# A change to a kernel

A Trainium2 kernel in raw Bass. Each change is traced through the code before it is run; then its result is given, and at the end why.

## The inputs

From the reference program:

~~~python
kernel_name = 'mk_gnn_preln_d4_gnn_r32_599a65'
~~~

The reference program's inputs, by name, type and shape:

~~~text
x: float32 [3125, 128]
src: int32 [50000]
dst: int32 [50000]
edge_attr_16: float32 [50000, 16]
edge_attr_20: float32 [50000, 20]
edge_attr_32: float32 [50000, 32]
edge_weight1: float32 [50000, 1]
L0_gnn_W_node: float32 [128, 128]
L0_gnn_fc1: float32 [32, 128]
L0_gnn_b1: float32 [128]
L0_gnn_fc2: float32 [128, 128]
L0_gnn_b2: float32 [128]
L0_gnn_fc3: float32 [128, 128]
L0_gnn_b3: float32 [128]
L0_gnn_W_sh: float32 [16, 128]
L0_gnn_aW1: float32 [160, 128]
L0_gnn_ab1: float32 [128]
L0_gnn_aW2: float32 [128, 128]
L0_gnn_ab2: float32 [128]
L0_gnn_aW3: float32 [128, 8]
L0_gnn_ab3: float32 [8]
L0_gnn_W_out: float32 [128, 128]
L1_gnn_W_ee: float32 [277, 128]
L1_gnn_b_ee: float32 [128]
L1_gnn_W_res: float32 [128, 128]
L1_gnn_b_res: float32 [128]
L1_gnn_Wq: float32 [3, 128, 384]
L1_gnn_bq: float32 [3, 384]
L1_gnn_Wk: float32 [3, 128, 384]
L1_gnn_bk: float32 [3, 384]
L1_gnn_Wv: float32 [3, 128, 384]
L1_gnn_bv: float32 [3, 384]
L1_gnn_We: float32 [3, 128, 384]
L1_gnn_be: float32 [3, 384]
L1_gnn_Ws: float32 [3, 128, 128]
L1_gnn_bs: float32 [3, 128]
L1_gnn_W_ctr: float32 [256, 128]
L1_gnn_b_ctr: float32 [128]
L2_gnn_W_self0: float32 [128, 128]
L2_gnn_W_neigh0: float32 [128, 128]
L2_gnn_b0: float32 [128]
L2_gnn_W_self1: float32 [128, 128]
L2_gnn_W_neigh1: float32 [128, 128]
L2_gnn_b1: float32 [128]
L3_gnn_W1: float32 [128, 256]
L3_gnn_b1: float32 [256]
L3_gnn_g1: float32 [256]
L3_gnn_be1: float32 [256]
L3_gnn_W2: float32 [256, 256]
L3_gnn_b2: float32 [256]
L3_gnn_g2: float32 [256]
L3_gnn_be2: float32 [256]
L3_gnn_W3: float32 [256, 128]
L3_gnn_b3: float32 [128]
L3_gnn_g3: float32 [128]
L3_gnn_be3: float32 [128]
~~~

## The kernel

This version passes the check below. Parts that the changes do not touch are left out, as marked.

~~~python
from contextlib import ExitStack, contextmanager
import concourse.bass as bass
from concourse import mybir
F32 = mybir.dt.float32
BF16 = mybir.dt.bfloat16
I32 = mybir.dt.int32
I16 = mybir.dt.int16
ALU = mybir.AluOpType
ACT = mybir.ActivationFunctionType
AX = mybir.AxisListType
RMAX = bass.bass_isa.ReduceOp.max
RADD = bass.bass_isa.ReduceOp.add
N, E, D, H = 3125, 50000, 128, 3
EA, SH, GEO, AH = 32, 16, 20, 8
WN = 42
NW = -(-N // WN)
NP = NW * WN
WH = WN * H
T = 6
S = 128 * T
V, HN, TH = 2, WN // 2, T // 2
HS, HW = S // V, HN * H
NV = NW * V
BM, NB = 3 * WN, NW // 3
CE = 512
NCU, NWU = 4, 3
NC = NCU * -(-E // (NCU * CE))
EP = NC * CE
EW = max(EP, E + S) + 256
# ... lines 30 to 32 left out
GQ = max(q for q in range(1, 7) if EW % q == 0)
NCOL, NCH = 450, 7
WC, NWC = 5, 15
CW = WC * WN
GK = GEO + 1
# ... lines 38 to 49 left out
class Steps:
    def __init__(self, sem, names, ahead=0):
        self.sem, self.per, self.ahead = sem, len(names), ahead
        self.at = {n: k + 1 for k, n in enumerate(names)}
    def of(self, turn, name):
        return (turn + self.ahead) * self.per + self.at[name]
    def prime(self, eng):
        eng.sem_inc(self.sem, self.ahead * self.per)
class Kit:
# ... lines 59 to 65 left out
        self.ps = ctx.enter_context(nc.psum_tensor("ps", [128, 8, 512], F32))
    def keep(self, name, shape, dt=F32):
        return self.ctx.enter_context(self.nc.sbuf_tensor(name, shape, dt))
    @contextmanager
    def phase(self, name):
# ... lines 71 to 73 left out
        def sem(what):
            used.append(sems.enter_context(nc.semaphore(f"{name}_{what}")))
            return used[-1]
        with ExitStack() as bufs:
            def sb(what, shape, dt=F32):
                return bufs.enter_context(nc.sbuf_tensor(f"{name}_{what}", shape, dt))
# ... lines 80 to 88 left out
def bc(ap, shape):
    return ap.to_broadcast(shape)
def prepare(k):
    nc, d = k.nc, k.dram
    k.ident = k.keep("ident", [128, 128])
# ... lines 94 to 97 left out
    k.iota_wn = k.keep("iota_wn", [128, WN])
# ... lines 99 to 102 left out
    k.dl = k.keep("dl_all", [128, NW, T])
    k.sd = k.keep("sd_all", [128, NW, 2 * T], I32)
    k.sd_in = k.ctx.enter_context(nc.semaphore("sd_all_in"))
    inside_in = k.ctx.enter_context(nc.semaphore("inside_in"))
# ... lines 107 to 116 left out
        first = sb("first", [128, 128])
# ... lines 118 to 125 left out
        at = sb("at", [128, 2])
# ... lines 127 to 134 left out
        x_in, dst_in, made, spread, pe_sums, dve = (
            sem(n) for n in ("x_in", "dst_in", "made", "spread", "pe_sums", "dve"))
# ... lines 137 to 238 left out
        at = sp.value_load(k.starts[0:1, bass.ds(w, 1)], min_val=0, max_val=E)
        sp.dma_start(k.sd[:, :, :].rearrange("p w c -> p (w c)")[:, bass.ds(w * (2 * TH), 2 * TH)],
                     k.dram["sd"][bass.ds(at, HS), :].rearrange("(p j) s -> p (j s)", j=TH)).then_inc(k.sd_in, 16)
def layer_norm(k, name, src, out, parts=1, relu=False, gain=None, shift=None, add=False, beside=None):
# ... lines 243 to 250 left out
        centred, squared, var_ok, std_ok, rec_ok, scaled, moved, stored, made = (
            sem(n) for n in ("centred", "squared", "var_ok", "std_ok", "rec_ok", "scaled", "moved", "stored", "made"))
# ... lines 253 to 255 left out
        last = gain is None and not add
# ... lines 257 to 378 left out
        rows = sb("rows", [BM, 4, width])
# ... lines 380 to 382 left out
        made, copied = sem("made"), sem("copied")
# ... lines 384 to 386 left out
            base = sb("base", [128, NW, V, TH])
# ... lines 388 to 436 left out
def edge_messages(k, a_all):
    nc, d = k.nc, k.dram
    U, V = NCU, NWU
    with k.phase("em") as (sb, sem, block, hop):
# ... lines 441 to 444 left out
        bias = sb("bias", [128, 4])
# ... lines 446 to 452 left out
        t1, t2, t3, msg = (sb(n, [128, 2, 4, D]) for n in ("t1", "t2", "t3", "msg"))
        w_in, zeroed, made = sem("w_in"), sem("zeroed"), sem("made")
        idx_in, feat_in = ([sem(f"{n}{u}") for u in range(U)] for n in ("idx_in", "feat_in"))
# ... lines 456 to 459 left out
        act_ = Steps(sem("act"), ["H1", "A1", "H2", "A2"], U)
        act_msg = Steps(sem("act_msg"), ["MSG"], U)
        gathered = Steps(sem("gathered"), ["GA"], U)
        dve_ = Steps(sem("dve"), ["A3", "TB", "TG", "TS"], U)
        HB, AB, SCALE, SHB, A3, ADJ = range(6)
        sd = sb("sd", [128, V, 2 * T], I32)
        base = sb("base", [128, 1])
        srcf, dl, near, blk, res, ok1, ok, key0, key = (sb(n, [128, V, T]) for n in
# ... lines 468 to 500 left out
        def _(sp):
            def load(c, u):
                sp.dma_start(idx[:, u, :], edges[bass.ds(c, 1), :, :].rearrange("c p q -> (c p) q")).then_inc(idx_in[u], 16)
                sp.wait_ge(late.sem, late.of(c - U, "SH"))
                sp.dma_start(feat[0:EA, u, :], d["ea32"][bass.ds(c, 1), :, :].rearrange("c p q -> (c p) q")).then_inc(feat_in[u], 16)
                sp.dma_start(feat[EA:EA + SH, u, :], d["sh16"][bass.ds(c, 1), :, :].rearrange("c p q -> (c p) q")).then_inc(feat_in[u], 16)
# ... lines 507 to 510 left out
            def load_window(w, v):
                at = sp.value_load(k.starts[0:1, bass.ds(w * 2, 1)], min_val=0, max_val=E)
                sp.wait_ge(keyed.sem, keyed.of(w - V, "DL"))
# ... lines 514 to 547 left out
        def _(pool):
# ... lines 549 to 555 left out
            with pool.Fori(0, NC // U) as i:
                for u in range(U):
# ... lines 558 to 562 left out
                    for j in range(4):
                        pool.indirect_dma_start(out=gs[:, u, j, :], out_offset=None, in_=d["rows0"],
                                                in_offset=bass.IndirectOffsetOnAxis(ap=idx[:, u, 2 * j:2 * j + 1], axis=0)
                                                ).then_inc(rows_in[u], 16)
                        pool.indirect_dma_start(out=gd[:, u, j, :], out_offset=None, in_=d["rows0d"],
                                                in_offset=bass.IndirectOffsetOnAxis(ap=idx[:, u, 2 * j + 1:2 * j + 2], axis=0)
                                                ).then_inc(rows_in[u], 16)
        @block.tensor
        def _(pe):
# ... lines 572 to 606 left out
            def turn(c, u, i, beside):
                begin(c, u, i)
                finish(c - 1, (u - 1) % U)
                middle(c, u)
                beside()
# ... lines 612 to 631 left out
        def _(act):
# ... lines 633 to 641 left out
            def turn(c, u, i, beside):
                layers(c, u)
                message(c - 1, (u - 1) % U, i if u else i - 1)
                beside()
# ... lines 646 to 661 left out
        def _(dve):
# ... lines 663 to 680 left out
            def turn(c, u, i, beside):
                ends(c, u, i)
                beside()
                finish(c - 1, (u - 1) % U)
# ... lines 685 to 724 left out
def edge_softmax(k, a_all):
    nc, d = k.nc, k.dram
    ns = NC * 4
    with k.phase("es") as (sb, sem, block, hop):
        part, most, total, inv = (sb(n, [128, AH]) for n in ("part", "most", "total", "inv"))
        part2 = sb("part2", [128, AH])
        dst = sb("dst", [128, ns], I32)
        pair = sb("pair", [128, ns, 2])
        dst_in, dst_ok, masked, dve, pooled, exped, out = (sem(n) for n in ("dst_in", "dst_ok", "masked", "dve", "pooled", "exped", "out"))
        flat = a_all[:, :, :, :].rearrange("p c j h -> p (c j) h")
        by_head = a_all[:, :, :, :].rearrange("p c j h -> p h (c j)")
        last = a_all[:, NC - NCU:NC, :, :].rearrange("p c j h -> p c (j h)")
        whole = bc
        @block.sync
        def _(sp):
# ... lines 740 to 744 left out
            sp.dma_start(d["pair"][0:EP, :].rearrange("(c p j) s -> p c (j s)", p=128, j=4),
                         pair[:, :, :].rearrange("p (c j) s -> p c (j s)", j=4)).then_inc(out, 16)
            sp.wait_ge(out, 16)
        @block.gpsimd
        def _(pool):
            pool.affine_select(out=last, in_=last, compare_op=ALU.is_ge, fill=-1e30,
                               base=(E - (NC - NCU) * CE) // 4 - 1, pattern=[[-CE // 4, NCU], [0, 4 * AH]], channel_multiplier=-1).then_inc(masked, 1)
# ... lines 752 to 756 left out
        def _(act):
            act.wait_ge(dve, 2)
            nc.scalar.activation(flat, flat, ACT.Exp).then_inc(exped, 1)
            act.wait_ge(dst_in, 16)
            nc.scalar.activation(pair[:, :, 1], dst[:, :], ACT.Copy).then_inc(dst_ok, 1)
        @block.vector
        def _(v):
            v.wait_ge(masked, 1)
            nc.vector.tensor_reduce(part[:, :], by_head, AX.X, ALU.max).then_inc(dve, 1)
            v.wait_ge(pooled, 1)
            nc.vector.tensor_tensor(flat, flat, whole(most[:, :].unsqueeze(1), [128, ns, AH]), ALU.subtract).then_inc(dve, 1)
            v.wait_ge(exped, 1)
            nc.vector.tensor_reduce(part2[:, :], by_head, AX.X, ALU.add).then_inc(dve, 1)
            v.wait_ge(pooled, 2)
            nc.vector.reciprocal(inv[:, :], total[:, :]).then_inc(dve, 1)
            v.wait_ge(dve, 4)
            nc.vector.tensor_scalar(part[:, :], inv[:, :], 1.0 / AH, None, ALU.mult).then_inc(dve, 1)
            v.wait_ge(dve, 5)
            nc.vector.tensor_tensor(flat, flat, whole(part[:, :].unsqueeze(1), [128, ns, AH]), ALU.mult).then_inc(dve, 1)
            v.wait_ge(dve, 6)
# ... lines 777 to 800 stand in the diff
            with sp.If(sp.value_load(k.fits[0:1, 0:1], min_val=0, max_val=1) == 1):
# ... lines 802 to 901 stand in the diff
        loads = []
        prog = []
        for p, ts in enumerate(terms):
            row = []
            for n, (src, feat) in enumerate(ts):
                w = sb(f"w{p}_{n}", [128, D])
                loads.append((w[:, :], src))
# ... lines 909 to 911 left out
        if bias is not None:
            bt = sb("bt", [128, parts])
            loads.append((bt[:, :], bias))
        w_in, summed, moved, stored = (sem(n) for n in ("w_in", "summed", "moved", "stored"))
        tmp = sb("tmp", [128, 2, NCOL])
        @block.sync
        def _(sp):
            k.clear_old(sp)
            for to, src in loads:
                sp.dma_start(to, src).then_inc(w_in, 16)
# ... lines 922 to 933 left out
        def _(dve):
            dve.wait_ge(w_in, 16 * len(loads))
            for n in range(NCH * parts):
# ... lines 937 to 939 left out
                src = k.ps[:, n % 4, 0:NCOL]
                if bt is None:
                    if add is None:
                        nc.vector.tensor_copy(outT[:, p, cols], src).then_inc(stored, 1)
                    else:
                        nc.vector.tensor_tensor(outT[:, p, cols], add[:, cols], src, ALU.add).then_inc(stored, 1)
# ... lines 946 to 953 left out
def geometry_parts(k, part):
    nc, d = k.nc, k.dram
    rows, size, pieces = GK * GQ, EW // GQ, 4
# ... lines 957 to 1003 left out
def attention_queries(k, l, x, wait_parts=False):
    nc, d = k.nc, k.dram
    U = 3
    with k.phase(f"aq{l}") as (sb, sem, block, hop):
# ... lines 1008 to 1021 left out
        act_ = Steps(sem("act"), [f"QK{h}" for h in range(H)] + ["HI0", "HI1"], U)
        dve_ = Steps(sem("dve"), ["REST0", "REST1", "MID", "LO"], U)
# ... lines 1024 to 1052 left out
        def _(pe):
# ... lines 1054 to 1058 left out
            def first(c):
# ... lines 1060 to 1088 left out
        def _(act):
# ... lines 1090 to 1092 left out
            def queries(c, u):
                act.wait_ge(pe_q, c + 1)
                for h in range(H):
                    nc.scalar.activation(q[:, u, h, :], k.ps[:, h // 2, (h % 2) * CW:(h % 2 + 1) * CW], ACT.Identity,
                                         bias=hb[:, 0, h:h + 1]).then_inc(act_q.sem, 1)
            def keys(c, u, i):
                act.wait_ge(out[u], i * outs + outs)
                for h in range(H):
                    act.wait_ge(pe_both, c * H + h + 1)
                    nc.scalar.activation(qt[:, u, :, :, h, :].rearrange("p w t n -> p t w n"),
                                         k.ps[:, 4 + h, 0:2 * CW].rearrange("p (t w n) -> p t w n", t=2, n=HN),
                                         ACT.Copy).then_inc(act_.sem, 1)
                act.wait_ge(pe_geo, c + 1)
                for n in range(2):
                    nc.scalar.activation(part[:, u, 0, :, heads[n], :].rearrange("p w h n -> p h w n"), geo_bank(n),
                                         ACT.Copy).then_inc(act_.sem, 1)
            queries(0, 0)
            with act.Fori(0, NWC // U - 1) as i:
# ... lines 1111 to 1119 left out
        def _(dve):
            for h in range(H):
                dve.wait_ge(mixed, h + 1)
                nc.vector.tensor_copy(eg[:, h, :], k.ps[:, h, 0:D + GK]).then_inc(mixed_c, 1)
            dve_.prime(dve)
            s = dve_.sem
            with dve.Fori(0, NWC // U) as i:
                for u in range(U):
                    c = U * i + u
                    for n in range(2):
                        dve.wait_ge(act_.sem, act_.of(c, f"HI{n}"))
                        nc.vector.tensor_tensor(rest[:, u, :, heads[n], :].rearrange("p w h n -> p h w n"), geo_bank(n),
                                                part[:, u, 0, :, heads[n], :].rearrange("p w h n -> p h w n"), ALU.subtract
                                                ).then_inc(s, 1)
                    dve.wait_ge(s, dve_.of(c, "REST1"))
                    nc.vector.tensor_copy(part[:, u, 1, :, :, :], rest[:, u, :, :, :]).then_inc(s, 1)
                    dve.wait_ge(s, dve_.of(c, "MID"))
                    nc.vector.tensor_tensor(part[:, u, 2, :, :, :], rest[:, u, :, :, :], part[:, u, 1, :, :, :],
                                            ALU.subtract).then_inc(s, 1)
def attention_windows(k, l):
# ... lines 1140 to 1151 stand in the diff
        y = sb("y", [128, U, T, F])
        sel = sb("sel", [128, U, T, HN], BF16)
        off = sb("off", [128, U, T, H, HN], BF16)
        yT = sb("yT", [D, U, 2, S])
        p = sb("p", [M, U, HS])
        pT = sb("pT", [128, U, TH, M])
# ... lines 1158 to 1164 stand in the diff
        weights_turned = Steps(sem("weights_turned"), ["PT"], U)
        summed = Steps(sem("summed"), ["AG"], U)
        yT_ok = Steps(sem("yT_ok"), ["T0", "T1", "T2"], U)
        pT_ok = Steps(sem("pT_ok"), ["P"], U)
        exped = Steps(sem("exped"), ["E"], U)
# ... lines 1170 to 1186 stand in the diff
                             d["qt"][bass.ds(w, 1), :, :, :].rearrange("w k t n -> (w k) (t n)")).then_inc(in_[u], 16)
                sp.dma_start(qs[:, u, :, :].rearrange("k v n -> k (v n)"),
                             d["qs"][bass.ds(w, 1), :, :].rearrange("w k n -> (w k) n")).then_inc(in_[u], 16)
            def store(w, u):
                sp.wait_ge(ag_ok.sem, ag_ok.of(w, "AG"))
                for v in range(V):
                    sp.dma_start(d["agr"][bass.ds(w, 1), v * HW:(v + 1) * HW, :].rearrange("w k n -> (w k) n"),
                                 agr[64 * v:64 * v + HW, u, :]).then_inc(out[u], 16)
            k.clear_old(sp)
            with sp.If(sp.value_load(k.fits[0:1, 0:1], min_val=0, max_val=1) == 1):
                for u in range(U):
                    load(u, u)
                with sp.Fori(0, NW // U - 1) as i:
                    for u in range(U):
                        w = U * i + u
                        load(w + U, u)
# ... lines 1203 to 1206 left out
                    sp.wait_ge(out[u], 32 * (NW // U + 1))
        @block.gpsimd
        def _(pool):
            with pool.If(pool.value_load(k.fits[0:1, 0:1], min_val=0, max_val=1) == 1):
                with pool.Fori(0, NW // U) as i:
                    for u in range(U):
# ... lines 1213 to 1223 stand in the diff
            def turn_features(w, u, i):
                pe.wait_ge(rows_in[u], (i + 1) * 16 * T + rows_base[u])
                pe.wait_ge(ready.sem, ready.of(w, "DX"))
                for n in range(3):
                    pe.wait_ge(yT_ok.sem, yT_ok.of(w - 1, f"T{n}"))
                    for q in range(4):
                        what, j = divmod(4 * n + q, T)
                        m = nc.tensor.transpose(k.ps[:, n, q * 128:(q + 1) * 128],
                                                y[:, u, j, what * D:(what + 1) * D], k.ident[:, :])
# ... lines 1233 to 1241 stand in the diff
                pe.wait_ge(ready.sem, ready.of(w, "OFF"))
                for j in range(TH):
                    for v in range(V):
                        nc.tensor.matmul(rows_(v)[:, j * 128:(j + 1) * 128],
                                         off[:, u, v * TH + j, :, :].rearrange("p h n -> p (h n)"), k.far[:, :],
                                         start=False, stop=False)
                pe.wait_ge(yT_ok.sem, yT_ok.of(w, "T2"))
                for t in range(2):
                    for v in range(V):
                        m = nc.tensor.matmul(rows_(v), qt[:, u, v, t, :], yT[:, u, t, v * HS:(v + 1) * HS],
                                             start=False, stop=t == 1)
                m.then_inc(scored.sem, 1)
            def turn_weights(w, u, i):
                pe.wait_ge(exped.sem, exped.of(w, "E"))
                pe.wait_ge(pT_ok.sem, pT_ok.of(w - 1, "P"))
                for j in range(TH):
                    m = nc.tensor.transpose(k.ps[:, TURN, j * M:(j + 1) * M], p[:, u, j * 128:(j + 1) * 128], k.ident[0:M, 0:M])
                m.then_inc(weights_turned.sem, 1)
            def sums(w, u, i):
                pe.wait_ge(pT_ok.sem, pT_ok.of(w, "P"))
                pe.wait_ge(ag_ok.sem, ag_ok.of(w - 1, "AG"))
                for j in range(TH):
                    for v in range(V):
# ... lines 1265 to 1288 stand in the diff
        def _(act):
            def copy_features(w, u, i):
                for n in range(3):
                    act.wait_ge(turned.sem, turned.of(w, f"T{n}"))
                    act.sem_inc(hop["act"], 1)
                    act.wait_ge(scored.sem, scored.of(w - U, "S"))
                    nc.scalar.activation(yT[:, u, :, :].rearrange("p t s -> p (t s)")[:, n * 512:(n + 1) * 512], k.ps[:, n, :],
                                         ACT.Copy).then_inc(yT_ok.sem, 1)
            def exponentials(w, u, i):
# ... lines 1298 to 1304 stand in the diff
                act.sem_inc(hop["act"], 1)
                act.wait_ge(summed.sem, summed.of(w - U, "AG"))
                nc.scalar.activation(pT[:, u, :, :].rearrange("p j m -> p (j m)"), k.ps[:, TURN, 0:TH * M], ACT.Copy).then_inc(pT_ok.sem, 1)
            def copy_sums(w, u, i):
                act.wait_ge(summed.sem, summed.of(w, "AG"))
                act.sem_inc(hop["act"], 1)
                act.wait_ge(out[u], (i + 1) * 32)
# ... lines 1312 to 1336 stand in the diff
        def _(dve):
            def weigh(w, u, i):
# ... lines 1339 to 1345 stand in the diff
                nc.vector.tensor_tensor(sel[:, u, :, :], bc(k.iota_wn[:, 0:HN].unsqueeze(1), [128, T, HN]),
                                        bc(k.dl[:, bass.ds(w, 1), :].rearrange("p w t -> p (w t)").unsqueeze(2), [128, T, HN]),
                                        ALU.is_equal).then_inc(s, 1)
                dve.wait_ge(s, ready.of(w, "SEL"))
                nc.vector.tensor_scalar(off[:, u, :, :, :], bc(sel[:, u, :, :].unsqueeze(2), [128, T, H, HN]), -1.0, None,
                                        ALU.add).then_inc(s, 1)
# ... lines 1352 to 1358 stand in the diff
                s = soft.sem
                dve.wait_ge(exped.sem, exped.of(w, "E"))
# ... lines 1361 to 1384 stand in the diff
    nc, d = k.nc, k.dram
    U = 3
    with k.phase(f"ao{l}") as (sb, sem, block, hop):
        wv = sb("wv", [D, H * D])
        we = sb("we", [D, H * D])
        w_eeT = sb("w_eeT", [D, 2 * D + GK + 1])
# ... lines 1391 to 1394 left out
        bias = sb("bias", [D, 1])
        ex = sb("ex", [D, H * D])
        eg = sb("eg", [GK, H * D])
# ... lines 1398 to 1401 left out
        ax, ad = (sb(n, [D, U, WC * V, H, HN]) for n in ("ax", "ad"))
        ag = sb("ag", [GK, U, WC * V, H, HN])
# ... lines 1404 to 1406 left out
        turned = Steps(sem("turned"), ["T0", "T1"], U)
        pe_ = Steps(sem("pe"), ["OUT"], U)
        act_ = Steps(sem("act"), ["AX0", "AD0", "AG0", "AX1", "AD1", "AG1"], U)
        dve_ = Steps(sem("dve"), ["OWN", "Y", "OUT"] + (["RELU"] if l else []), U)
# ... lines 1411 to 1415 left out
        def _(sp):
            k.clear_old(sp)
            for to, src in loads:
                sp.dma_start(to, src).then_inc(w_in, 16)
            sp.dma_start(has[:, :], d["deg"].partition_broadcast(128)).then_inc(deg_in, 16)
            with sp.Fori(0, NWC // U) as i:
                for u in range(U):
                    c = U * i + u
                    sp.wait_ge(pe_.sem, pe_.of(c - U, "OUT"))
# ... lines 1425 to 1532 left out
def attention_layers(k):
    nc, d = k.nc, k.dram
    with ExitStack() as l1:
# ... lines 1536 to 1552 left out
        dense(k, "ctr", k.xT[:, :].unsqueeze(1), [[(d["W_ctr"][0:D, :], h0[:, 0, :]), (d["W_ctr"][D:2 * D, :], x[:, 0, :])]],
              bias=d["b_ctr"], add=k.xT[:, :])
# ... lines 1555 to 1584 left out
def aggregate(k, name, h, out, scale, parts=1, loops=False, bias=None):
# ... lines 1586 to 1589 left out
    with k.phase(name) as (sb, sem, block, hop):
# ... lines 1591 to 1594 left out
        scaled, turned, hi_ok, rest_ok, mid_ok, lo_ok, summed, added, times_ok, stored = (
# ... lines 1596 to 1603 left out
        def windows(c):
            return min(AW, NW - c * AW)
# ... lines 1606 to 1656 left out
        def _(dve):
            with dve.If(dve.value_load(k.fits[0:1, 0:1], min_val=0, max_val=1) == 1):
# ... lines 1659 to 1684 left out
                for n, (c, p) in enumerate(chunks):
# ... lines 1686 to 1688 left out
                    sums = k.ps[:, 2 + n % 4, 0:size]
# ... lines 1690 to 1705 left out
def adjacency_layers(k):
    nc, d = k.nc, k.dram
    x3 = k.xT[:, :].unsqueeze(1)
    with ExitStack() as both:
# ... lines 1710 to 1712 left out
        with ExitStack() as l2:
            h, sums, h1 = (l2.enter_context(nc.sbuf_tensor(f"l2_{n}", [128, 1, NP], F32)) for n in ("h", "sums", "h1"))
# ... lines 1715 to 1719 left out
        with ExitStack() as l3:
            a, b = (l3.enter_context(nc.sbuf_tensor(f"l3_{n}", [128, 2, NP], F32)) for n in ("a", "b"))
            col = l3.enter_context(nc.sbuf_tensor("l3_col", [128, 10], F32))
            with k.phase("l3w") as (sb, sem, block, hop):
                w_in = sem("w_in")
                at = 0
# ... lines 1726 to 1747 left out
def general_sums(k, name, out, rows=None, weights=None, deg=None, h=None, scale=None, parts=1, loops=False, bias=None):
    nc, d = k.nc, k.dram
    with k.phase(name) as (sb, sem, block, hop):
        sd = sb("sd", [128, 2 * T], I32)
        pair = sb("pair", [128, T, 2])
        row = sb("row", [128, T, parts * D])
        bases = sb("bases", [128, NW])
        dl = sb("dl", [128, T])
        sel = sb("sel", [128, T, WN])
        wsel = sb("wsel", [128, T, WN])
# ... lines 1758 to 1761 left out
        bias_in, idx_in, made, table_ok, scaled, turned, copied, node_out, deg_in, ended = (sem(n) for n in (
            "bias_in", "idx_in", "made", "table_ok", "scaled", "turned", "copied", "node_out", "deg_in", "ended"))
        rows_in = k.general_rows.pop() if rows is None else None
        pe_ = Steps(sem("pe"), ["SUM"], 1)
        dve_ = Steps(sem("dve"), ["DL", "SEL", "WSEL", "ADD"] + (["DEG"] if deg is not None else []), 1)
        loaded = 16 * (1 + (weights is not None) + (rows is not None))
        last = dve_.per - 1
# ... lines 1769 to 1790 left out
                    sp.wait_ge(dve_.sem, dve_.of(NG * NW - 1, "DEG"))
# ... lines 1792 to 1828 left out
                        pe.wait_ge(dve_.sem, dve_.of(t, "WSEL"))
# ... lines 1830 to 1872 left out
                        dve.wait_ge(pe_.sem, pe_.of(t, "SUM"))
# ... lines 1874 to 1900 left out
    W = D if l == 0 else 2 * D
    JH = T // 2
    SCALE = float(D) ** -0.5
# ... lines 1904 to 1906 left out
        sd = sb("sd", [128, 2 * T], I32)
# ... lines 1908 to 1913 left out
        dl = sb("dl", [128, T])
        sel = sb("sel", [128, T, WN], BF16)
# ... lines 1916 to 1920 left out
        one, now = sb("one", [WH, 1]), sb("now", [WH, 1])
        agr = sb("agr", [WH, NW, SW])
        rows_in = k.general_rows.pop()
        made, out = sem("made"), sem("out")
        names = (["DL", "SEL", "OFF0", "OFF", "A", "B"], ["DL", "SEL", "OFF0", "OFF", "A", "B"], ["DL", "SEL", "OFF0", "OFF", "A", "B", "C"])
        ps_ = range(3)
        idx_in = [sem(f"idx_in{n}") for n in ps_]
        q_in = [sem(f"q_in{n}") for n in ps_]
        dx_ok = [Steps(sem(f"dx_ok{n}"), ["DX"], 1) for n in ps_]
        turned = [Steps(sem(f"turned{n}"), ["T0", "T1", "T2"], 1) for n in ps_]
        yT_ok = [Steps(sem(f"yT_ok{n}"), ["T0", "T1", "T2"], 1) for n in ps_]
        scored = [Steps(sem(f"scored{n}"), ["S"] + (["PT", "SUM"] if n == 2 else []), 1) for n in ps_]
        exped = [Steps(sem(f"exped{n}"), ["E"] + (["P0", "P1"] if n == 2 else []), 1) for n in ps_]
        dve_ = [Steps(sem(f"dve{n}"), names[n], 1) for n in ps_]
# ... lines 1935 to 2034 left out
                                act.wait_ge(scored[n].sem, scored[n].of(t, "S"))
# ... lines 2036 to 2071 left out
                                dve.wait_ge(scored[n].sem, scored[n].of(t, "S"))
# ... lines 2073 to 2077 left out
                                dve.wait_ge(exped[n].sem, exped[n].of(t, "E"))
# ... lines 2079 to 2083 left out
                                dve.wait_ge(scored[n].sem, scored[n].of(t, "SUM"))
# ... lines 2085 to 2097 left out
def gnn_kernel(nc, dram, out):
    with ExitStack() as ctx:
        k = Kit(nc, dram, ctx)
        prepare(k)
        with ExitStack() as l0:
# ... lines 2103 to 2109 left out
            with ExitStack() as l0a:
                a_all = l0a.enter_context(nc.sbuf_tensor("a_all", [128, NC, 4, AH], F32))
# ... lines 2112 to 2136 left out
    src = np.zeros(EW, np.int32)
# ... lines 2138 to 2184 left out
~~~

## The check

Each version is built for the chip and then run in the instruction-level simulator with its race detector on. The run must end, and the outputs must be finite and agree with the reference within bounds. A version can fail by a data race, a semaphore race, a deadlock, NaN or inf, wrong values, a read of memory that it has not written, or a refusal by the build. The simulator fills memory that was never written with NaN and refuses most reads of bytes that still belong to an earlier tile.

## Change 1, to the kernel above

~~~diff
--- before.py
+++ after.py
@@ -777,24 +777,22 @@
             nc.vector.tensor_reduce(pair[:, :, 0], flat, AX.X, ALU.add).then_inc(dve, 1)
 def window_sums(k, aggT):
     nc, d = k.nc, k.dram
-    U, LAG = 5, 2
-    R = 32 + HN
+    U = 5
     with k.phase("ws") as (sb, sem, block, hop):
-        pair = sb("pair", [128, U, V, TH, 2])
-        msg = sb("msg", [128, U, V, TH * D])
-        sel = sb("sel", [128, U, T, HN], BF16)
-        wsel = sb("wsel", [128, U, T, HN])
+        pair = sb("pair", [128, U, T, 2])
+        msg = sb("msg", [128, U, T * D])
+        base = sb("base", [128, 1])
+        dl = sb("dl", [128, U, T])
+        sel = sb("sel", [128, U, T, WN], BF16)
+        wsel = sb("wsel", [128, U, T, WN])
         one = sb("one", [128, 1], BF16)
-        rows = sb("rows", [R, U, D])
         deg = sb("deg", [1, NP])
-        made, cleared = sem("made"), sem("cleared")
-        in_ = [sem(f"in{u}") for u in range(U)]
+        made = sem("made")
+        pair_in, msg_in = ([sem(f"{n}{u}") for u in range(U)] for n in ("pair_in", "msg_in"))
         deg_out = sem("deg_out")
-        dve_ = Steps(sem("dve"), ["SEL", "WSEL"], U)
-        pe_ = Steps(sem("pe"), ["AGG", "DEG"], U)
-        act_ = Steps(sem("act"), ["ROWS", "DEG"], U)
-        turned = Steps(sem("turned"), ["TURN"], U)
-        moved = Steps(sem("moved"), ["AGG"], U)
+        dve_ = Steps(sem("dve"), ["DL", "SEL", "WSEL", "BASE"], U)
+        pe_ = Steps(sem("pe"), ["DEG", "AGG"], U)
+        act_ = Steps(sem("act"), ["DEG", "AGG"], U)
         @block.sync
         def _(sp):
             k.clear_old(sp)
@@ -802,100 +800,81 @@
                 with sp.Fori(0, NW // U) as i:
                     for u in range(U):
                         w = U * i + u
-                        sp.wait_ge(pe_.sem, pe_.of(w - U, "DEG"))
-                        for v in range(V):
-                            at = sp.value_load(k.starts[0:1, bass.ds(w * V + v, 1)], min_val=0, max_val=E)
-                            sp.dma_start(pair[:, u, v, :, :].rearrange("p j s -> p (j s)"),
-                                         d["pair"][bass.ds(at, HS), :].rearrange("(p j) s -> p (j s)", j=TH)).then_inc(in_[u], 16)
-                            sp.dma_start(msg[:, u, v, :], d["msg"][bass.ds(at, HS), :].rearrange("(p j) f -> p (j f)", j=TH)
-                                         ).then_inc(in_[u], 16)
+                        at = sp.value_load(k.starts[0:1, bass.ds(w * V, 1)], min_val=0, max_val=E)
+                        sp.wait_ge(pe_.sem, pe_.of(w - U, "AGG"))
+                        sp.dma_start(msg[:, u, :], d["msg"][bass.ds(at, S), :].rearrange("(p j) f -> p (j f)", j=T)).then_inc(msg_in[u], 16)
                 sp.wait_ge(act_.sem, act_.of(NW - 1, "DEG"))
                 sp.dma_start(d["deg"].unsqueeze(0), deg[:, :]).then_inc(deg_out, 16)
                 sp.wait_ge(deg_out, 16)
         @block.gpsimd
         def _(pool):
+            pool.memset(base[:, :], 0.0).then_inc(made, 1)
             pool.memset(one[:, :], 1.0).then_inc(made, 1)
         @block.vector
         def _(dve):
-            nc.vector.memset(k.ps[0:64, 0:U, 0:D], 0.0).then_inc(cleared, 1)
             with dve.If(dve.value_load(k.fits[0:1, 0:1], min_val=0, max_val=1) == 1):
                 dve_.prime(dve)
+                dve.wait_ge(made, 2)
                 s, of = dve_.sem, dve_.of
                 with dve.Fori(0, NW // U) as i:
                     for u in range(U):
                         w = U * i + u
-                        dve.wait_ge(pe_.sem, pe_.of(w - U, "DEG"))
-                        nc.vector.tensor_tensor(sel[:, u, :, :], bc(k.iota_wn[:, 0:HN].unsqueeze(1), [128, T, HN]),
-                                                bc(k.dl[:, bass.ds(w, 1), :].rearrange("p w t -> p (w t)").unsqueeze(2), [128, T, HN]),
-                                                ALU.is_equal).then_inc(s, 1)
+                        dve.wait_ge(pair_in[u], (i + 1) * 16)
+                        dve.wait_ge(s, of(w - 1, "BASE"))
+                        nc.vector.tensor_scalar(dl[:, u, :], pair[:, u, :, 1], base[:, 0:1],
+                                                None, ALU.subtract).then_inc(s, 1)
+                        dve.wait_ge(s, of(w, "DL"))
+                        nc.vector.tensor_tensor(sel[:, u, :, :], bc(k.iota_wn[:, :].unsqueeze(1), [128, T, WN]),
+                                                bc(dl[:, u, :].unsqueeze(2), [128, T, WN]), ALU.is_equal).then_inc(s, 1)
                         dve.wait_ge(s, of(w, "SEL"))
-                        dve.wait_ge(in_[u], (i + 1) * 64)
-                        nc.vector.tensor_tensor(wsel[:, u, :, :], sel[:, u, :, :],
-                                                bc(pair[:, u, :, :, 0:1].rearrange("p v j s -> p (v j) s"), [128, T, HN]),
+                        nc.vector.tensor_tensor(wsel[:, u, :, :], sel[:, u, :, :], bc(pair[:, u, :, 0:1], [128, T, WN]),
                                                 ALU.mult).then_inc(s, 1)
+                        nc.vector.tensor_scalar(base[:, :], base[:, :], float(WN), None, ALU.add).then_inc(s, 1)
         @block.tensor
         def _(pe):
-            def sums(w, u):
+            def sums(w, u, i):
+                pe.wait_ge(dve_.sem, dve_.of(w, "SEL"))
+                pe.wait_ge(act_.sem, act_.of(w - U, "AGG"))
+                for j in range(T):
+                    m = nc.tensor.matmul(k.ps[0:1, u, D:D + WN], one[:, :], sel[:, u, j, :], start=j == 0, stop=j == T - 1)
+                m.then_inc(pe_.sem, 1)
                 pe.wait_ge(dve_.sem, dve_.of(w, "WSEL"))
-                pe.wait_ge(act_.sem, act_.of(w - U, "DEG"))
-                for j in range(TH):
-                    for v in range(V):
-                        m = nc.tensor.matmul(k.ps[32 * v:32 * v + HN, u, 0:D], wsel[:, u, v * TH + j, :],
-                                             msg[:, u, v, j * D:(j + 1) * D], start=j == 0, stop=j == TH - 1)
+                pe.wait_ge(msg_in[u], (i + 1) * 16)
+                for j in range(T):
+                    m = nc.tensor.matmul(k.ps[:, u, 0:WN], msg[:, u, j * D:(j + 1) * D], wsel[:, u, j, :],
+                                         start=j == 0, stop=j == T - 1)
                 m.then_inc(pe_.sem, 1)
-                for j in range(TH):
-                    m = nc.tensor.matmul(k.ps[0:1, u, D:D + WN], one[:, :],
-                                         sel[:, u, :, :].rearrange("p (v j) n -> p j v n", v=V)[:, j, :, :],
-                                         start=j == 0, stop=j == TH - 1)
-                m.then_inc(pe_.sem, 1)
-            def turn(w, u):
-                pe.wait_ge(act_.sem, act_.of(w, "ROWS"))
-                pe.wait_ge(moved.sem, moved.of(w - 2, "AGG"))
-                pe.sem_inc(hop["pe"], 1)
-                nc.tensor.transpose(k.ps[:, U + u % 3, 0:R], rows[:, u, :], k.ident[0:R, 0:R]).then_inc(turned.sem, 1)
-            def windows(i, first=False):
-                for u in range(U):
-                    sums(U * i + u, u)
-                    if u >= LAG or not first:
-                        turn(U * i + u - LAG, (u - LAG) % U)
-            pe.wait_ge(cleared, 1)
-            pe.wait_ge(made, 1)
+            pe.wait_ge(made, 2)
             with pe.If(pe.value_load(k.fits[0:1, 0:1], min_val=0, max_val=1) == 1):
                 pe_.prime(pe)
-                turned.prime(pe)
-                windows(0, first=True)
-                with pe.Fori(1, NW // U) as i:
-                    windows(i)
-                for w in range(NW - LAG, NW):
-                    turn(w, w % U)
+                with pe.Fori(0, NW // U) as i:
+                    for u in range(U):
+                        sums(U * i + u, u, i)
         @block.scalar
         def _(act):
-            def copy(w, u):
+            def load(w, u):
+                at = act.value_load(k.starts[0:1, bass.ds(w * V, 1)], min_val=0, max_val=E)
+                act.wait_ge(pe_.sem, pe_.of(w - U, "AGG"))
+                act.dma_start(pair[:, u, :, :].rearrange("p j s -> p (j s)"),
+                              d["pair"][bass.ds(at, S), :].rearrange("(p j) s -> p (j s)", j=T)).then_inc(pair_in[u], 16)
+            def place(w, u):
                 act.wait_ge(pe_.sem, pe_.of(w, "DEG"))
-                act.wait_ge(turned.sem, turned.of(w - U, "TURN"))
                 act.sem_inc(hop["act"], 1)
-                nc.scalar.activation(rows[:, u, :], k.ps[0:R, u, 0:D], ACT.Copy).then_inc(act_.sem, 1)
                 nc.scalar.activation(deg[:, bass.ds(w * WN, WN)], k.ps[0:1, u, D:D + WN], ACT.Copy).then_inc(act_.sem, 1)
-            def place(w, u):
-                act.wait_ge(turned.sem, turned.of(w, "TURN"))
+                act.wait_ge(pe_.sem, pe_.of(w, "AGG"))
                 act.sem_inc(hop["act"], 1)
-                nc.scalar.activation(aggT[:, bass.ds(w * WN, WN)].rearrange("p (v n) -> p v n", v=V),
-                                     k.ps[:, U + u % 3, 0:64].rearrange("p (v n) -> p v n", v=V)[:, :, 0:HN],
-                                     ACT.Copy).then_inc(moved.sem, 1)
-            def windows(i, first=False):
-                for u in range(U):
-                    copy(U * i + u, u)
-                    if u >= LAG or not first:
-                        place(U * i + u - LAG, (u - LAG) % U)
+                nc.scalar.activation(aggT[:, bass.ds(w * WN, WN)], k.ps[:, u, 0:WN], ACT.Copy).then_inc(act_.sem, 1)
             with act.If(act.value_load(k.fits[0:1, 0:1], min_val=0, max_val=1) == 1):
                 act_.prime(act)
-                moved.prime(act)
-                windows(0, first=True)
-                with act.Fori(1, NW // U) as i:
-                    windows(i)
-                for w in range(NW - LAG, NW):
-                    place(w, w % U)
-                act.wait_ge(moved.sem, moved.of(NW - 1, "AGG"))
+                for u in range(U):
+                    load(u, u)
+                with act.Fori(0, NW // U - 1) as i:
+                    for u in range(U):
+                        place(U * i + u, u)
+                        load(U * i + u + U, u)
+                for u in range(U):
+                    place(NW - U + u, u)
+                act.wait_ge(act_.sem, act_.of(NW - 1, "AGG"))
 def dense(k, name, outT, terms, bias=None, relu=False, add=None, parts=1):
     nc = k.nc
     with k.phase(name) as (sb, sem, block, hop):
@@ -1140,12 +1119,12 @@
     nc, d = k.nc, k.dram
     U = 5
     W = D if l == 0 else 2 * D
-    F = W + GK if l else 2 * D + GK
+    F, G0 = 288, 2 * D
     M = 64 + HW
     SCALE = float(D) ** -0.5
     table = d[f"lrows{l}"]
     with k.phase(f"aw{l}") as (sb, sem, block, hop):
-        sd = sb("sd", [128, U, 2 * T], I32)
+        src = sb("src", [128, U, T], I32)
         geoS = sb("geoS", [KS, U, S], BF16)
         qt = sb("qt", [D, U, V, 2, HW])
         qs = sb("qs", [KS, U, V, HW], BF16)
@@ -1158,7 +1137,8 @@
         mx, neg, den, den3, inv = (sb(n, [M, U]) for n in ("mx", "neg", "den", "den3", "inv"))
         agr = sb("agr", [M, U, SW])
         cleared = sem("cleared")
-        idx_in, in_, out = ([sem(f"{n}{u}") for u in range(U)] for n in ("idx_in", "in", "out"))
+        in_, out = ([sem(f"{n}{u}") for u in range(U)] for n in ("in", "out"))
+        indexed = Steps(sem("indexed"), ["SRC"], U)
         rows_in, rows_base = k.rows_in, list(k.rows_base)
         turned = Steps(sem("turned"), ["T0", "T1", "T2"], U)
         scored = Steps(sem("scored"), ["S"], U)
@@ -1170,17 +1150,14 @@
         ag_ok = Steps(sem("ag_ok"), ["AG"], U)
         ready = Steps(sem("ready"), ["DX", "SEL", "OFF"], U)
         soft = Steps(sem("soft"), ["MAX", "NEG", "DEN", "INV"], U)
-        SCORE, TURN, SUM = 3, 5, 7
+        SCORE, TURN, SUM = (3, 4, 3, 4, 6), 5, 7
         @block.sync
         def _(sp):
             def load(w, u):
                 at = [sp.value_load(k.starts[0:1, bass.ds(w * V + v, 1)], min_val=0, max_val=E) for v in range(V)]
                 sp.wait_ge(summed.sem, summed.of(w - U, "AG"))
                 for v in range(V):
-                    sp.dma_start(sd[:, u, 2 * TH * v:2 * TH * (v + 1)],
-                                 d["sd"][bass.ds(at[v], HS), :].rearrange("(p j) s -> p (j s)", j=TH)).then_inc(idx_in[u], 16)
-                for v in range(V):
-                    sp.dma_start(y[:, u, TH * v:TH * (v + 1), F - GK:F],
+                    sp.dma_start(y[:, u, TH * v:TH * (v + 1), G0:G0 + GK],
                                  d["geo"][bass.ds(at[v], HS), :].rearrange("(p j) f -> p j f", j=TH)).then_inc(in_[u], 16)
                     sp.dma_start(geoS[:, u, v * HS:(v + 1) * HS], d["geoS"][:, bass.ds(at[v], HS)]).then_inc(in_[u], 16)
                 sp.dma_start(qt[:, u, :, :, :].rearrange("k v t n -> k (v t n)"),
@@ -1213,11 +1190,11 @@
                         w = U * i + u
                         pool.wait_ge(summed.sem, summed.of(w - U, "AG"))
                         pool.sem_inc(hop["pool"], 1)
-                        pool.wait_ge(idx_in[u], (i + 1) * 32)
+                        pool.wait_ge(indexed.sem, indexed.of(w, "SRC"))
                         pool.sem_inc(hop["pool"], 1)
                         for j in range(T):
                             pool.indirect_dma_start(out=y[:, u, j, 0:W], out_offset=None, in_=table,
-                                                    in_offset=bass.IndirectOffsetOnAxis(ap=sd[:, u, 2 * j:2 * j + 1], axis=0)
+                                                    in_offset=bass.IndirectOffsetOnAxis(ap=src[:, u, j:j + 1], axis=0)
                                                     ).then_inc(rows_in[u], 16)
         @block.tensor
         def _(pe):
@@ -1233,9 +1210,9 @@
                     m.then_inc(turned.sem, 1)
             def scores(w, u, i):
                 pe.wait_ge(in_[u], (i + 1) * 96)
-                pe.wait_ge(exped.sem, exped.of(w - 1, "E"))
+                pe.wait_ge(exped.sem, exped.of(w - 1 if u == 0 else w - 2, "E"))
                 def rows_(v):
-                    return k.ps[64 * v:64 * v + HW, SCORE, 0:HS]
+                    return k.ps[64 * v:64 * v + HW, SCORE[u], 0:HS]
                 for v in range(V):
                     nc.tensor.matmul(rows_(v), qs[:, u, v, :],
                                      geoS[:, u, v * HS:(v + 1) * HS].rearrange("f (p j) -> f j p", j=TH), start=True, stop=False)
@@ -1265,24 +1242,27 @@
                         m = nc.tensor.matmul(k.ps[64 * v:64 * v + HW, SUM, 0:SW], pT[:, u, j, 64 * v:64 * v + HW],
                                              y[:, u, v * TH + j, 0:SW], start=j == 0, stop=j == TH - 1)
                 m.then_inc(summed.sem, 1)
-            def turn(w, u, i):
+            def turn(w, u, i, first=False, last=False):
                 before = (w - 1, (u - 1) % U, i if u else i - 1)
-                turn_features(w, u, i)
-                turn_weights(*before)
                 scores(w, u, i)
-                sums(*before)
-            pe.wait_ge(cleared, 2)
+                if not first:
+                    turn_weights(*before)
+                if not last:
+                    turn_features(w + 1, (u + 1) % U, i if u < U - 1 else i + 1)
+                if not first:
+                    sums(*before)
+            pe.wait_ge(cleared, 4)
             with pe.If(pe.value_load(k.fits[0:1, 0:1], min_val=0, max_val=1) == 1):
                 for s in (turned, scored, weights_turned, summed):
                     s.prime(pe)
                 turn_features(0, 0, 0)
-                scores(0, 0, 0)
+                turn(0, 0, 0, first=True)
                 with pe.Fori(0, NW // U - 1) as i:
                     for u in range(1, U):
                         turn(U * i + u, u, i)
                     turn(U * i + U, 0, i + 1)
                 for u in range(1, U):
-                    turn(NW - U + u, u, NW // U - 1)
+                    turn(NW - U + u, u, NW // U - 1, last=u == U - 1)
                 turn_weights(NW - 1, U - 1, NW // U - 1)
                 sums(NW - 1, U - 1, NW // U - 1)
         @block.scalar
@@ -1298,7 +1278,7 @@
                 act.wait_ge(soft.sem, soft.of(w, "NEG"))
                 act.sem_inc(hop["act"], 1)
                 act.wait_ge(weights_turned.sem, weights_turned.of(w - U, "PT"))
-                nc.scalar.activation(p[:, u, :], k.ps[0:M, SCORE, 0:HS], ACT.Exp, bias=neg[:, u:u + 1], scale=SCALE,
+                nc.scalar.activation(p[:, u, :], k.ps[0:M, SCORE[u], 0:HS], ACT.Exp, bias=neg[:, u:u + 1], scale=SCALE,
                                      accum_out=den[:, u:u + 1]).then_inc(exped.sem, 1)
             def copy_weights(w, u, i):
                 act.wait_ge(weights_turned.sem, weights_turned.of(w, "PT"))
@@ -1312,25 +1292,28 @@
                 act.wait_ge(soft.sem, soft.of(w, "INV"))
                 act.sem_inc(hop["act"], 1)
                 nc.scalar.activation(agr[:, u, :], k.ps[0:M, SUM, 0:SW], ACT.Copy, scale=inv[:, u:u + 1]).then_inc(ag_ok.sem, 1)
-            def turn(w, u, i):
+            def turn(w, u, i, first=False, last=False):
                 before = (w - 1, (u - 1) % U, i if u else i - 1)
-                copy_features(w, u, i)
-                copy_weights(*before)
+                if not first:
+                    copy_weights(*before)
+                if not last:
+                    copy_features(w + 1, (u + 1) % U, i if u < U - 1 else i + 1)
                 exponentials(w, u, i)
-                copy_sums(*before)
+                if not first:
+                    copy_sums(*before)
             with act.If(act.value_load(k.fits[0:1, 0:1], min_val=0, max_val=1) == 1):
                 for s in (yT_ok, pT_ok, exped, ag_ok):
                     s.prime(act)
                 for u in range(U):
                     act.sem_inc(out[u], 32)
                 copy_features(0, 0, 0)
-                exponentials(0, 0, 0)
+                turn(0, 0, 0, first=True)
                 with act.Fori(0, NW // U - 1) as i:
                     for u in range(1, U):
                         turn(U * i + u, u, i)
                     turn(U * i + U, 0, i + 1)
                 for u in range(1, U):
-                    turn(NW - U + u, u, NW // U - 1)
+                    turn(NW - U + u, u, NW // U - 1, last=u == U - 1)
                 copy_weights(NW - 1, U - 1, NW // U - 1)
                 copy_sums(NW - 1, U - 1, NW // U - 1)
         @block.vector
@@ -1339,7 +1322,7 @@
                 dve.wait_ge(rows_in[u], (i + 1) * 16 * T + rows_base[u])
                 dve.wait_ge(in_[u], (i + 1) * 96)
                 dve.wait_ge(summed.sem, summed.of(w - U, "AG"))
-                nc.vector.tensor_tensor(y[:, u, :, D:2 * D], y[:, u, :, W - D:W], bc(y[:, u, :, F - GK:F - GK + 1], [128, T, D]),
+                nc.vector.tensor_tensor(y[:, u, :, D:2 * D], y[:, u, :, W - D:W], bc(y[:, u, :, G0:G0 + 1], [128, T, D]),
                                         ALU.mult).then_inc(ready.sem, 1)
             def mask(w, u, i):
                 s = ready.sem
@@ -1352,7 +1335,7 @@
             def maximum(w, u, i):
                 s = soft.sem
                 dve.wait_ge(scored.sem, scored.of(w, "S"))
-                nc.vector.tensor_reduce(mx[:, u:u + 1], k.ps[0:M, SCORE, 0:HS], AX.X, ALU.max).then_inc(s, 1)
+                nc.vector.tensor_reduce(mx[:, u:u + 1], k.ps[0:M, SCORE[u], 0:HS], AX.X, ALU.max).then_inc(s, 1)
                 dve.wait_ge(s, soft.of(w, "MAX"))
                 nc.vector.tensor_scalar(neg[:, u:u + 1], mx[:, u:u + 1], FLOOR, -SCALE, ALU.max, ALU.mult).then_inc(s, 1)
             def denominator(w, u, i):
@@ -1361,24 +1344,37 @@
                 nc.vector.tensor_scalar(den3[:, u:u + 1], den[:, u:u + 1], 1e-16, float(H), ALU.add, ALU.mult).then_inc(s, 1)
                 dve.wait_ge(s, soft.of(w, "DEN"))
                 nc.vector.reciprocal(inv[:, u:u + 1], den3[:, u:u + 1]).then_inc(s, 1)
-            def turn(w, u, i, more=True):
+            def indices(w, u):
+                nc.vector.tensor_copy(src[:, u, :].unsqueeze(1), k.sd[:, bass.ds(w, 1), :].rearrange("p w (t s) -> p w t s", s=2)[:, :, :, 0]
+                                      ).then_inc(indexed.sem, 1)
+            def turn(w, u, i, first=False, last=False, more=True):
+                if more:
+                    indices(w + U - 1, (u - 1) % U)
+                if not last:
+                    after = (w + 1, (u + 1) % U, i if u < U - 1 else i + 1)
+                    weigh(*after)
+                    mask(*after)
+                if not first:
+                    denominator(w - 1, (u - 1) % U, i if u else i - 1)
                 maximum(w, u, i)
-                if more:
-                    weigh(w + 1, (u + 1) % U, i if u < U - 1 else i + 1)
-                    mask(w + 1, (u + 1) % U, i if u < U - 1 else i + 1)
-                denominator(w, u, i)
-            nc.vector.memset(k.ps[32:64, SCORE, :], 0.0).then_inc(cleared, 1)
-            nc.vector.memset(k.ps[32:64, SUM, :], 0.0).then_inc(cleared, 1)
+            for bank in sorted(set(SCORE)) + [SUM]:
+                nc.vector.memset(k.ps[32:64, bank, :], 0.0).then_inc(cleared, 1)
             with dve.If(dve.value_load(k.fits[0:1, 0:1], min_val=0, max_val=1) == 1):
                 ready.prime(dve)
                 soft.prime(dve)
+                indexed.prime(dve)
+                for u in range(U - 1):
+                    indices(u, u)
                 weigh(0, 0, 0)
                 mask(0, 0, 0)
+                turn(0, 0, 0, first=True)
                 with dve.Fori(0, NW // U - 1) as i:
-                    for u in range(U):
+                    for u in range(1, U):
                         turn(U * i + u, u, i)
-                for u in range(U):
-                    turn(NW - U + u, u, NW // U - 1, more=u < U - 1)
+                    turn(U * i + U, 0, i + 1)
+                for u in range(1, U):
+                    turn(NW - U + u, u, NW // U - 1, last=u == U - 1, more=False)
+                denominator(NW - 1, U - 1, NW // U - 1)
         for u in range(U):
             k.rows_base[u] += NW // U * 16 * T
 def attention_outputs(k, l, h0, x, outT):
~~~

### Trace

1. Hunks in order.
   - `window_sums` buffers: half-window `pair`, `msg`, `sel`, `wsel` become full windows (T=6, WN=42). `rows`, `turned`, `moved`, `cleared` go; `base`, `dl`, `pair_in`, `msg_in` arrive; the steps become DL, SEL, WSEL, BASE and DEG, AGG.
   - `window_sums` queues: SP loads `msg`, ACT loads `pair`, and DVE builds `dl` from a running base. PE writes DEG, then AGG, in bank u; ACT copies both.
   - `attention_windows` buffers: F=288, G0=256, `src` replaces `sd`, `indexed` replaces `idx_in`, and SCORE is (3, 4, 3, 4, 6).
   - SP and Pool: two index loads go; gathers read `src`.
   - PE, ACT, DVE: turns are reordered with first/last flags; four PSUM memsets; `indices` copies from `k.sd`.

2. Sizes. NW = 75, U = 5 and NW // U = 15. EP = 51200 and E + S = 50768, so `d["msg"][bass.ds(at, S), :]` stays within the first EP rows. `pair` stores exactly `d["pair"][0:EP, :]`, so even at = 50000 reads written rows. One 768-edge span covers two halves of 384, and extra edges carry later destinations. The `fits` computation is left out.

3. Does `pair[..., 1]` hold the destination? `edge_softmax` writes `pair[:, :, 1]` from `dst` with Copy and stores it. At w = 0, `base` is 0 after the Pool memset and `dve.wait_ge(made, 2)`. At w = 37, `base` is 37·42 = 1554, and at w = 74 it is 3108. All are exact in fp32. Equality with columns 0..41 selects the window. The fills of `iota_wn` and `dst` are left out.

4. DVE chain. BASE(w-1) is waited for before DL(w), DL before SEL, SEL before WSEL. BASE(w) overwrites `base` after DL(w) has completed, since SEL waited for it. The next turn waits for BASE. No same-engine stale read remains.

5. Can `sel[:, u]` be rewritten while PE reads it? DVE has only `pair_in[u] >= (i + 1) * 16`. The DMA behind it was issued after `act.wait_ge(pe_.sem, pe_.of(w - U, "AGG"))`, and PE completes matmuls in order, so both reads of the slot are over. The same wait covers `wsel`. AGG itself waited for WSEL, which covers `pair`. SP uses the AGG wait for `msg`.

6. First and last trips. PE primes 5·2 = 10, and the wait for w = 4 is (4-5+5)·2+2 = 10, so all five ACT loads start. ACT's loop runs i = 0..13, placing 0..69 and loading 5..74; the tail places 70..74. PE at w = 5 needs ACT AGG of window 0, which `place(0, 0)` gives without needing window 5. SP's last wait on ACT is DEG of 74, in the order in which ACT increments. No cycle.

7. Operands. The DEG matmul is [128,1] by [128,42], bf16 on both sides, into one partition. AGG is fp32 `msg` [128,128] by fp32 `wsel` [128,42] into 128 partitions. AGG's `start=True` clears bits but leaves the DEG data, and the DEG group has ended by then. The output is already transposed, so `aggT` takes it directly, in the (v n) order of the old copy.

8. Is bank u shared in time? PE increments DEG, then waits only for WSEL and `msg_in`. ACT wakes on DEG(w) and reads `k.ps[0:1, u, D:D + WN]`, while PE may write `k.ps[:, u, 0:WN]`. PE's ACT wait is for w - U, not w. The bytes are disjoint (columns 128..169 against 0..41), but bank and quadrant 0 are the same. The Trainium skill's PSUM page says that on silicon this raises a collision by bank × quadrant. The old order had ACT wait for DEG after both groups. No line closes this; by byte ranges there is no race, by bank there is one.

9. `attention_windows` data. G0 = 256 equals the old F - GK for all three layers: 277 - 21. Gathers write 0:W with W ≤ 256, and geo fills 256:277; nothing printed reads past that except through SW, left out. The net growth is 1320 - 120 = 1200 bytes per partition; the total cannot be formed.

10. Index source. `k.sd` is filled per half-window with 2·TH numbers, so `[:, w, :]` is (v, j, s), matching t = v·TH + j. The old `sd` had the same order. The int32 copy is exact for node numbers. The wait on `k.sd_in` is left out. `indices` runs for 0..3 up front, for 4 in turn 0, and in turn w for w + 4; turn 70 gives 74. `more=False` ends it.

11. Is `src[:, (u-1)%U]` free in turn w? The slot belonged to w - 1. `weigh(w - 1)`, run in turn w - 2, waited for all six gathers through `rows_in`. The slot is free. Pool waits for `indexed.of(w, "SRC")`, increments six higher than w with the prime of 5.

12. Score banks. u = 2 and u = 3 reuse the bank of w - 2 and wait for E(w - 2). u = 1 reuses w - 3, u = 0 reuses w - 3 with a wait for w - 1, and u = 4 reuses w - 5. E follows NEG, which follows MAX, so both readers are done. Banks 0..2 hold features, 5 TURN, 7 SUM: disjoint. The memsets cover 3, 4, 6, 7, four increments against `cleared, 4`.

13. Turn order at w = 5. PE: scores(5) needs E(4); ACT's turn 4 did copy_features(5), then exponentials(4), needing DVE maximum(4), needing scores(4). PE's turn 4 issued scores(4) before turn_features(5). All satisfied. PE then turns weights 4 and features 6, and sums 4 waits for P(4), ACT's first job of turn 5. DVE does weigh(6), denominator(4), maximum(5). `copy_sums(4)` needs INV(4), issued before MAX(5). No cycle.

14. `soft` order: MAX0, NEG0, DEN0, INV0, MAX1, so the step numbers hold. The tails do turn 74 with `last=True`, then weights, sums and denominator of 74. Loop-edge arguments (i + 1 at u = 4) match the slots.

15. Weighing. Counts, waits, values and turn order close throughout. The riskiest new access is ACT's DEG read beside PE's AGG write in bank u. Its bytes are closed by `act.wait_ge(pe_.sem, pe_.of(w, "DEG"))`, its bank by nothing. If the race detector judges whole banks, the version would fail there first, as a race; if it judges bytes, nothing printed should fail. The rest is consistent, so a pass is forecast narrowly, with the bank conflict as the main alternative.

Verdict before the run: it passes the check (chance of passing: 57 in 100).

### Result

The version failed with a data race.

~~~text
PsumBankConflict: PSUM bank conflict (core 0): Activation READ(ps) and the earlier PE WRITE(ps) both use PSUM bank 0, partitions 0-31, and nothing orders them: the earlier instruction is PE instruction #3405 and engine Activation is only synchronized with PE instructions through #3399.
Prior Instruction I-3623 :  PE Matmult out=[dt.float32@ps_set:[[4096, 128], [1, 42]]] in=[dt.float32@ws_wsel_set+210:[[1260, 128], [1, 42]], dt.float32@ws_msg_set+640:[[3840, 128], [1, 128]]] start_tensor_calc=False stop_tensor_calc=True tile_size=(128, 128) tile_position=(0, 0)  update:S[ws_pe]++1
Current Instruction I-3857 : ACT Activation out=[dt.float32@ws_deg_set:R[Activation_tmp_3855][[3150, 1], [1, 42]]] in=[dt.float32@ps_set+128:[[4096, 1], [1, 42]], 0, 1, 0] func=ActivationFunctionType.Copy  update:S[ws_act]++1
~~~

## Trying a fix

Step 8 found this. PE #3405 is the last AGG matmul (`wsel` offset 210 = 5·42); `place` read `ps+128` synchronized only through #3399, by the "DEG" wait. ACT's first wait must cover AGG; the existing `w - U` wait then protects reuse of the bank.

~~~diff
--- before.py
+++ after.py
@@ -859,5 +859,5 @@
                               d["pair"][bass.ds(at, S), :].rearrange("(p j) s -> p (j s)", j=T)).then_inc(pair_in[u], 16)
             def place(w, u):
-                act.wait_ge(pe_.sem, pe_.of(w, "DEG"))
+                act.wait_ge(pe_.sem, pe_.of(w, "AGG"))
                 act.sem_inc(hop["act"], 1)
                 nc.scalar.activation(deg[:, bass.ds(w * WN, WN)], k.ps[0:1, u, D:D + WN], ACT.Copy).then_inc(act_.sem, 1)
~~~

Both ACT reads of bank u now follow both PE groups of window w, and PE returns to that bank only after ACT's AGG copy. No count changes. AGG needs only WSEL and `msg_in`, neither of which needs `place(w, u)`, so no cycle arises. The second AGG wait becomes redundant. The remaining risk is a fault in the reordered `attention_windows` or in left-out lines, which the first failure would have hidden. Chance of passing: 85 in 100.

The patched version passed the check.

The run confirms that the patch leaves no bank conflict the check reports; the patched version was not run on a chip. It cures the fault and gives up the overlap of the degree copy with AGG of the same window. "ACT's first wait must cover AGG" is too strong: PE could instead wait for `act_.of(w, "DEG")` before the AGG group, so that ACT's degree read ends before AGG writes the bank. That order was not run. The second AGG wait adds no order.

## Why change 1 failed

The deciding rule is bank × 32-partition quadrant, not bytes; the Trainium skill's PSUM page states it. Before the change PE issued AGG first and DEG last, so ACT's one wait for DEG covered both groups.

The kernel's results could be wrong on a chip: the page measured TensorE writes against ScalarE reads raising `PSUM_COLLISION`, disjoint columns included, with mostly wrong data read. Whether these two instructions overlap in time on a chip was not run.

The trace in hindsight. Step 8 reached the fault: "No line closes this". Step 15 then undid it with "if it judges bytes, nothing printed should fail", and forecast a pass. It assumed without evidence that the detector might judge by bytes, though step 8 had already cited the skill's bank × quadrant rule. Its sentence that waits "close throughout" is false as well, since step 8 had left this access without one. An access with no ordering line should have decided the verdict.

Step 8 also noted that the old order had ACT wait for DEG after both groups. The change reversed the groups and kept a DEG wait, which thereby lost that cover.

The step 6 count of 10, the step 9 growth of 1200 bytes and the step 12 bank reuse recount correctly, and the patched version passed with the `attention_windows` hunks unchanged.

To carry over. When a change reorders two matmul groups that share a PSUM bank and quadrant, check that each access by another engine to that bank and quadrant is ordered against both groups, even if it touches only the first group's columns. It may wait for the group issued last, or the later group may wait for it.
